# A change to a kernel

A Trainium2 kernel in raw Bass. Each change is traced through the code before it is run; then its result is given, and at the end why.

## The inputs

From the reference program:

~~~python
kernel_name = 'mk_gps_d1_gnn_r32_32dc75'
~~~

The reference program's inputs, by name, type and shape:

~~~text
x: float32 [96, 1024]
src: int32 [3072]
dst: int32 [3072]
edge_type_5: int32 [3072]
L0_gnn_edge_type_weights: float32 [4]
L0_gnn_wq: float32 [1024, 1024]
L0_gnn_bq: float32 [1024]
L0_gnn_wk: float32 [1024, 1024]
L0_gnn_bk: float32 [1024]
L0_gnn_wv: float32 [1024, 1024]
L0_gnn_bv: float32 [1024]
L0_gnn_wiq: float32 [1024, 1024]
L0_gnn_biq: float32 [1024]
L0_gnn_wik: float32 [1024, 1024]
L0_gnn_bik: float32 [1024]
L0_gnn_wiv: float32 [1024, 1024]
L0_gnn_biv: float32 [1024]
L0_gnn_wo: float32 [1024, 1024]
L0_gnn_bo: float32 [1024]
L0_mix_qkv_w: float32 [1024, 3072]
L0_mix_qkv_b: float32 [3072]
L0_mix_out_w: float32 [1024, 1024]
L0_mix_out_b: float32 [1024]
L0_mix_w1: float32 [1024, 128]
L0_mix_b1: float32 [128]
L0_mix_w2: float32 [128, 1024]
L0_mix_b2: float32 [1024]
L0_mix_g1: float32 [1024]
L0_mix_be1: float32 [1024]
L0_mix_g2: float32 [1024]
L0_mix_be2: float32 [1024]
L0_ffn_rhs: float32 [1024, 1024]
~~~

## The kernel

This version passes the check below. Parts that the changes do not touch are left out, as marked.

~~~python
from contextlib import ExitStack
import concourse.bass as bass
from concourse import mybir
F32 = mybir.dt.float32
BF16 = mybir.dt.bfloat16
I32 = mybir.dt.int32
ALU = mybir.AluOpType
ACT = mybir.ActivationFunctionType
AX = mybir.AxisListType
P = 128
N = 96
D = 1024
KT = D // P
H = 16
HD = D // H
E = 3072
EC = E // P
HALF = 512
TPB = KT // 2
LN_EPS = 1e-5
ATTN_EPS = 1e-6
ABSMAX_FLOOR = 1e-12
INT8_MAX = 127.0
ROUND = 1.5 * 2.0 ** 23
FAR = 1e30
DIGIT = 4
DIGIT0 = 80
ORDER = ["q", "mk", "mv", "mq", "k", "v", "q2", "ow", "k2", "v2", "w12", "wo"]
CHUNK = 2 * D
RING = 9
RHS_AFTER = 6
FIRST = {}
_n = 0
for _w in ORDER:
    FIRST[_w] = _n
    _n += 1 if _w == "w12" else 4
CHUNKS = _n
COLS = ["bq", "bk", "bv", "biq", "bik", "biv", "mqb", "mkb", "mvb", "outb", "g1", "be1", "g2", "be2"]
COL = {name: KT * i for i, name in enumerate(COLS)}
COL_B1 = KT * len(COLS)
NCOLS = COL_B1 + 1
def build(nc, x, weights, rhs, cols, rowbias, edge_cols, edge_rows, etw, out):
    assert CHUNKS % RING == 0
    with ExitStack() as ctx:
        sems = {}
        def ev(name):
            if name not in sems:
                sems[name] = ctx.enter_context(nc.semaphore(name))
            return sems[name]
        def sb(name, shape, dt=F32):
            return ctx.enter_context(nc.sbuf_tensor(name, shape, dt))
        ring = sb("ring", [P, RING, CHUNK])
        rhs_stage = sb("rhs_stage", [P, 2, CHUNK])
        rhs_q = sb("rhs_q", [P, 4, CHUNK], BF16)
        x_rows = sb("x_rows", [N, D])
        xn_rows = sb("xn_rows", [N, D])
        ln_rows = sb("ln_rows", [N, D])
        base_rows = sb("base_rows", [N, D])
        xnT = sb("xnT", [P, KT, N])
        lnT = sb("lnT", [P, KT, N])
        qT = sb("qT", [P, KT, N])
        kT = sb("kT", [P, KT, N])
        vT = sb("vT", [P, KT, N])
        mqT = sb("mqT", [P, KT, N])
        mkT = sb("mkT", [P, KT, N])
        mvT = sb("mvT", [P, KT, N])
        negT = sb("negT", [P, KT, N])
        expT = sb("expT", [P, KT, N])
        kf_rows = sb("kf_rows", [N, D])
        mv_rows = sb("mv_rows", [N, D])
        kvz = sb("kvz", [P, 2, KT, P])
        yT = sb("yT", [P, KT, N])
        late = sb("late", [P, E // 2 + EC * N // 2])
        cols_sb = sb("cols_sb", [P, NCOLS])
        rowb = sb("rowb", [2, D])
        hT = sb("hT", [P, N])
        ident = sb("ident", [P, P])
        identb = sb("identb", [P, P], BF16)
        upper = sb("upper", [P, P])
        blockm = sb("blockm", [P, P])
# ... lines 81 to 89 left out
        code = sb("code", [P, EC])
        is0 = sb("is0", [P, EC])
        junk = sb("junk", [P, P])
        dst_val = sb("dst_val", [P, EC, N], BF16)
        etw_sb = sb("etw_sb", [N, 4])
        sp_a = sb("sp_a", [N, 4])
        sp_b = sb("sp_b", [N, 4])
# ... lines 97 to 117 left out
        q8T = sb("q8T", [P, KT, N], BF16)
        eps = sb("eps", [N, 1])
        warm = sb("warm", [N, 1])
        y1T, owT = xnT, expT
        q2T, k2T, aT = mqT, mkT, vT
        y1_rows = kf_rows
        ln2_rows, ln2T = mv_rows, lnT
        probs = kvz[:, :, :, :].rearrange("p a b c -> p (a b c)")[0:N, 0:H * N].rearrange("p (h n) -> p h n", h=H)
        x1_rows, xl_rows = xn_rows, ln_rows
        q_rows = mv_rows[:, 0:D // 2].bitcast(BF16)
        probsT = late[0:N, 0:H * N].rearrange("p (h n) -> p h n", h=H)
        v2_rows = late[0:N, H * N:H * N + D]
        keyrow = late[0:2, 0:E // 2].bitcast(BF16)
        src_hot = late[:, E // 2:E // 2 + EC * N // 2].bitcast(BF16).rearrange("p (c n) -> p c n", c=EC)
        edge_row_i = rhs_q[:, :, :].rearrange("p a b -> p (a b)")[0:2, 0:2 * E].bitcast(I32)
        bank = [ctx.enter_context(nc.psum_tensor(f"bank{i}", [P, HALF], F32)) for i in range(8)]
        def slot(w, q):
            return ring[:, (FIRST[w] + q) % RING, :]
        def chunk_count(w, q):
            return FIRST[w] + q + 1
        def tiles(b):
            return bank[b][:, 0:TPB * N].rearrange("p (j n) -> p j n", j=TPB)
        def col(name, j0, j1):
            return cols_sb[:, COL[name] + j0:COL[name] + j1]
        def spread(ap, n):
            return ap.unsqueeze(2).to_broadcast([ap.shape[0], ap.shape[1], n])
        def group_heads(g):
            return range(8 * (g // 2) + g % 2, 8 * (g // 2) + 8, 2)
        block = ctx.enter_context(nc.Block())
        @block.sync
        def _(sp):
            sp.dma_start(x_rows[:, :], x).then_inc(ev("x_loaded"), 16)
            sp.dma_start(rowb[:, :], rowbias).then_inc(ev("rowb_loaded"), 16)
            for s in range(RING):
                sp.dma_start(ring[:, s, :], weights[s]).then_inc(ev(f"slot_full{s}"), 16)
            with sp.Fori(1, CHUNKS // RING) as r:
                for s in range(RING):
                    sp.wait_ge(ev("chunk_done"), r * RING + (s + 1 - RING))
                    sp.dma_start(ring[:, s, :], weights[bass.ds(r * RING + s, 1)].rearrange("a p n -> (a p) n"))\
                        .then_inc(ev(f"slot_full{s}"), 16)
            for h in range(2):
                sp.wait_ge(ev("out_ready"), h + 1)
                sp.dma_start(out[:, h * HALF:(h + 1) * HALF], x1_rows[:, h * HALF:(h + 1) * HALF])\
                    .then_inc(ev("out_stored"), 16)
            sp.wait_ge(ev("out_stored"), 32)
        @block.gpsimd
        def _(pool):
# ... lines 165 to 174 left out
            pool.iota(node_iota[:, :], [[1, N]], base=0, channel_multiplier=0,
                      allow_small_or_imprecise_dtypes=True).then_inc(ev("node_iota"), 1)
            pool.iota(digit_exp[:, :], [[DIGIT, EC]], base=DIGIT0, channel_multiplier=0).then_inc(ev("digit_exp"), 1)
            pool.wait_ge(ev("edge_rows_loaded"), 16)
            pool.tensor_copy(keyrow, edge_row_i).then_inc(ev("keyrow"), 1)
            pool.wait_ge(ev("edge_cols_loaded"), 16)
            pool.tensor_copy(edge_f[:, :, :], edge_i[:, :, :]).then_inc(ev("edge_f"), 1)
            pool.wait_ge(ev("x_loaded"), 16)
            pool.wait_ge(ev("rowbias_out"), 2)
            pool.tensor_tensor(base_rows[:, :], x_rows[:, :], base_rows[:, :], ALU.add).then_inc(ev("base0"), 1)
            pool.wait_ge(ev("chunk_done"), RHS_AFTER)
            for c in range(2):
                pool.dma_start(rhs_stage[:, c, :], rhs[c]).then_inc(ev(f"rhs_full{c}"), 16)
            for c in range(4):
                pool.wait_ge(ev("rhs_pmax"), c + 1)
                pool.partition_all_reduce(ramax[:, c % 2, :], ramax[:, c % 2, :], P,
                                          bass.bass_isa.ReduceOp.max).then_inc(ev("rhs_amax"), 1)
                if c + 2 < 4:
                    pool.wait_ge(ev("rhs_rounded"), c + 1)
                    pool.dma_start(rhs_stage[:, c % 2, :], rhs[c + 2]).then_inc(ev(f"rhs_full{c % 2}"), 16)
            pool.wait_ge(ev("base0"), 1)
            pool.wait_ge(ev("y1_rows"), 2)
            pool.tensor_tensor(base_rows[:, :], base_rows[:, :], y1_rows[:, :], ALU.add).then_inc(ev("base"), 1)
        @block.scalar
        def _(act):
            A = nc.scalar
            act.dma_start(edge_row_i, edge_rows).then_inc(ev("edge_rows_loaded"), 16)
            act.dma_start(edge_i[:, :, :], edge_cols).then_inc(ev("edge_cols_loaded"), 16)
            act.dma_start(cols_sb[:, :], cols).then_inc(ev("cols_loaded"), 16)
            act.dma_start(etw_sb[:, :], etw).then_inc(ev("etw_loaded"), 16)
            def deviation(i):
                act.wait_ge(ev("ln_stats"), i + 1)
                A.activation(sd[:, i:i + 1], mv[:, i, 1:2], ACT.Sqrt, bias=eps[:, :]).then_inc(ev("ln_sd"), 1)
            def add_bias(banks, h, dst, bias, name):
                for j in range(TPB * h, TPB * h + TPB):
                    ins = A.activation(dst[:, j, :], tiles(banks[h])[:, j % TPB, :], ACT.Identity,
                                       bias=col(bias, j, j + 1))
                ins.then_inc(ev(name), 1)
            def drain_T(w, banks, dst, bias, name):
                for h in range(2):
                    act.wait_ge(ev("chunk_done"), chunk_count(w, 2 * h + 1))
                    add_bias(banks, h, dst, bias, name)
            def copy_rows(dst, banks, ready, name):
                for h in range(2):
                    act.wait_ge(ev(ready), h + 1)
                    A.activation(dst[:, h * HALF:(h + 1) * HALF], bank[banks[h]][0:N, :], ACT.Copy).then_inc(ev(name), 1)
            def round_rhs(c):
                act.wait_ge(ev("rhs_scaled"), c + 1)
                st = rhs_stage[:, c % 2, :]
                A.activation(st, st, ACT.Copy, bias=ROUND).then_inc(ev("rhs_magic"), 1)
                act.wait_ge(ev("rhs_magic"), c + 1)
                A.activation(rhs_q[:, c, :], st, ACT.Copy, bias=-ROUND).then_inc(ev("rhs_rounded"), 1)
            act.wait_ge(ev("eps_set"), 1)
            A.activation(warm[:, :], eps[:, :], ACT.Sqrt).then_inc(ev("warm"), 1)
            deviation(0)
            act.wait_ge(ev("xn_tr"), 2)
            A.activation(xnT[:, TPB:KT, :], tiles(1), ACT.Copy).then_inc(ev("xnT_b"), 1)
            deviation(1)
            copy_rows(base_rows, (6, 7), "rowbias_ps", "rowbias_out")
            act.wait_ge(ev("etw_loaded"), 16)
            A.activation(sp_a[:, :], etw_sb[:, :], ACT.Abs).then_inc(ev("etw_abs"), 1)
            act.wait_ge(ev("etw_abs"), 1)
# ... lines 237 to 241 left out
            drain_T("mk", (0, 1), mkT, "mkb", "mkT")
            act.wait_ge(ev("mk_neg"), 1)
            A.activation(expT[:, :, :], negT[:, :, :], ACT.Exp).then_inc(ev("mk_exp"), 1)
            drain_T("mv", (2, 3), mvT, "mvb", "mvT")
            copy_rows(kf_rows, (4, 5), "kf_tr", "kf_rows")
            copy_rows(mv_rows, (6, 7), "mv_tr", "mv_rows")
            drain_T("mq", (0, 1), mqT, "mqb", "mqT")
            act.wait_ge(ev("mq_neg"), 1)
            A.activation(expT[:, :, :], negT[:, :, :], ACT.Exp).then_inc(ev("mq_exp"), 1)
            round_rhs(0)
            drain_T("k", (2, 3), kT, "bk", "kT")
            round_rhs(1)
            drain_T("v", (0, 1), vT, "bv", "vT")
            round_rhs(2)
            drain_T("q2", (2, 3), q2T, "biq", "q2T")
            round_rhs(3)
            drain_T("ow", (0, 1), owT, "outb", "owT")
            copy_rows(y1_rows, (4, 5), "y1_tr", "y1_rows")
            deviation(2)
            drain_T("k2", (2, 3), k2T, "bik", "k2T")
            for g in range(4):
                act.wait_ge(ev("scores_shifted"), g + 1)
                hs = group_heads(g)
                pg = probs[:, hs[0]:hs[-1] + 1:2, :]
                A.activation(pg, pg, ACT.Exp).then_inc(ev("probs_exp"), 1)
            act.wait_ge(ev("h_ps"), 1)
            A.activation(hT[:, :], bank[2][:, 0:N], ACT.Gelu, bias=cols_sb[:, COL_B1:COL_B1 + 1]).then_inc(ev("hT"), 1)
            act.wait_ge(ev("hT"), 1)
            A.activation(warm[:, :], eps[:, :], ACT.Sqrt).then_inc(ev("warm"), 1)
            act.wait_ge(ev("chunk_done"), chunk_count("v2", 3))
            for h in range(2):
                A.activation(v2_rows[:, h * HALF:(h + 1) * HALF], bank[h][0:N, :], ACT.Copy).then_inc(ev("v2_rows"), 1)
            for h in range(2):
                act.wait_ge(ev("pv_ps"), h + 1)
                add_bias((0, 1), h, aT, "biv", "aT")
            deviation(3)
# ... lines 278 to 285 left out
        def _(dve):
            V = nc.vector
# ... lines 288 to 304 left out
            def affine_T(banks, dst, g, b, ps_ready, name):
                for h in range(2):
                    js = slice(TPB * h, TPB * (h + 1))
                    dve.wait_ge(ev(ps_ready), h + 1)
                    V.tensor_tensor(dst[:, js, :], tiles(banks[h]), spread(col(g, js.start, js.stop), N), ALU.mult)\
                        .then_inc(ev(name + "_g"), 1)
                    dve.wait_ge(ev(name + "_g"), h + 1)
                    V.tensor_tensor(dst[:, js, :], dst[:, js, :], spread(col(b, js.start, js.stop), N), ALU.add)\
                        .then_inc(ev(name), 1)
            def features(src, neg, exp, ready, name):
                dve.wait_ge(ev(ready), 2)
                V.tensor_scalar(neg[:, :, :], src[:, :, :], 0.0, None, ALU.min).then_inc(ev(name + "_neg"), 1)
                dve.wait_ge(ev(name + "_exp"), 1)
                V.scalar_tensor_tensor(src[:, :, :], src[:, :, :], 0.0, exp[:, :, :], ALU.max, ALU.add)\
                    .then_inc(ev(name + "_feat"), 1)
# ... lines 320 to 332 left out
            V.tensor_copy(xnT[:, 0:TPB, :], tiles(0)).then_inc(ev("xnT_a"), 1)
# ... lines 334 to 345 left out
            V.tensor_tensor(code[:, :], etype, is0[:, :], ALU.add).then_inc(ev("code"), 1)
            dve.wait_ge(ev("code"), 1)
            dve.wait_ge(ev("digit"), 1)
            V.tensor_tensor(code[:, :], code[:, :], digit[:, :].bitcast(F32), ALU.mult).then_inc(ev("code"), 1)
            dve.wait_ge(ev("cols_loaded"), 16)
            affine_T((4, 5), lnT, "g1", "be1", "lnx_tr", "lnT")
            dve.wait_ge(ev("node_iota"), 1)
            iota_c = node_iota[:, :].unsqueeze(1).to_broadcast([P, EC, N])
            V.tensor_tensor(src_hot, iota_c, spread(esrc, N), ALU.is_equal).then_inc(ev("src_hot"), 1)
            V.tensor_tensor(dst_val[:, :, :], iota_c, spread(edst, N), ALU.is_equal).then_inc(ev("dst_hot"), 1)
            dve.wait_ge(ev("upper"), 1)
            dve.wait_ge(ev("keyc"), 1)
            for c in range(EC):
# ... lines 359 to 363 left out
                V.scalar_tensor_tensor(junk[:, :], bank[b][:, (c % TPB) * P:(c % TPB + 1) * P], keyc[:, c:c + 1],
                                       upper[:, :], ALU.is_equal, ALU.mult, accum_out=dup[:, c:c + 1])\
                    .then_inc(ev("dup"), 1)
            dve.wait_ge(ev("dup"), EC)
            V.scalar_tensor_tensor(code[:, :], dup[:, :], 0.0, code[:, :], ALU.is_equal, ALU.mult).then_inc(ev("code"), 1)
            dve.wait_ge(ev("code"), 3)
            dve.wait_ge(ev("dst_hot"), 1)
            V.tensor_tensor(dst_val[:, :, :], dst_val[:, :, :], spread(code[:, :], N), ALU.mult).then_inc(ev("dst_val"), 1)
            dve.wait_ge(ev("etw_ln"), 1)
            V.scalar_tensor_tensor(wmask[:, :], etw_sb[:, :], 0.0, sp_a[:, :], ALU.max, ALU.add).then_inc(ev("wmask"), 1)
            features(mkT, negT, expT, "mkT", "mk")
            dve.wait_ge(ev("mk_feat"), 1)
# ... lines 376 to 404 left out
            def max_rhs(c):
                dve.wait_ge(ev(f"rhs_full{c % 2}"), 16 * (c // 2 + 1))
                V.tensor_reduce(ramax[:, c % 2, :], rhs_stage[:, c % 2, :].rearrange("p (k n) -> p n k", k=KT),
                                AX.X, ALU.max, apply_absolute_value=True).then_inc(ev("rhs_pmax"), 1)
            def scale_rhs(c):
                st = rhs_stage[:, c % 2, :].rearrange("p (k n) -> p k n", k=KT)
                dve.wait_ge(ev("rhs_amax"), c + 1)
                sc = rscale[:, c * 256:(c + 1) * 256]
                V.tensor_scalar(sc, ramax[:, c % 2, :], ABSMAX_FLOOR, 1.0 / INT8_MAX, ALU.max, ALU.mult)\
                    .then_inc(ev("rhs_scale"), 1)
                dve.wait_ge(ev("rhs_scale"), c + 1)
                V.reciprocal(rinv[:, c % 2, :], sc).then_inc(ev("rhs_inv"), 1)
                dve.wait_ge(ev("rhs_inv"), c + 1)
                V.tensor_tensor(st, st, rinv[:, c % 2, :].unsqueeze(1).to_broadcast([P, KT, 256]), ALU.mult)\
                    .then_inc(ev("rhs_div"), 1)
                dve.wait_ge(ev("rhs_div"), c + 1)
                V.tensor_scalar(st, st, INT8_MAX, -INT8_MAX, ALU.min, ALU.max).then_inc(ev("rhs_scaled"), 1)
            max_rhs(0)
            max_rhs(1)
            scale_rhs(0)
            features(mqT, negT, expT, "mqT", "mq")
            dve.wait_ge(ev("z_sb"), 1)
            dve.wait_ge(ev("blockm"), 2)
            V.tensor_tensor(kvz[:, 1, :, :], blockm[:, :].unsqueeze(1).to_broadcast([P, KT, P]),
                            spread(z_sb[:, :], P), ALU.mult).then_inc(ev("kv"), 1)
            for h in range(2):
                dve.wait_ge(ev("kv_ps"), h + 1)
                V.tensor_tensor(kvz[:, 0, TPB * h:TPB * (h + 1), :], bank[4 + h][:, :].rearrange("p (j n) -> p j n", j=TPB),
                                blockm[:, :].unsqueeze(1).to_broadcast([P, TPB, P]), ALU.mult).then_inc(ev("kv"), 1)
            scale_rhs(1)
            for h in range(2):
                js = slice(TPB * h, TPB * (h + 1))
                dve.wait_ge(ev("den_ps"), h + 1)
                V.tensor_scalar(negT[:, js, :], tiles(6 + h), ATTN_EPS, None, ALU.max).then_inc(ev("den"), 1)
            dve.wait_ge(ev("den"), 2)
            V.reciprocal(negT[:, :, :], negT[:, :, :]).then_inc(ev("rden"), 1)
            dve.wait_ge(ev("rden"), 1)
            for h in range(2):
                js = slice(TPB * h, TPB * (h + 1))
                V.tensor_tensor(yT[:, js, :], tiles(4 + h), negT[:, js, :], ALU.mult).then_inc(ev("yT"), 1)
            for c in (2, 3):
                max_rhs(c)
                scale_rhs(c)
            for h in range(2):
                js = slice(TPB * h, TPB * (h + 1))
                dve.wait_ge(ev("owT"), h + 1)
                V.tensor_tensor(y1T[:, js, :], xnT[:, js, :], owT[:, js, :], ALU.add).then_inc(ev("y1T"), 1)
            layer_norm(2, y1_rows[:, :], ln2_rows[:, :], "y1_rows", (1, 2))
            affine_T((2, 3), ln2T, "g2", "be2", "ln2_tr", "ln2T")
            dve.wait_ge(ev("mask"), 4)
            def shift_scores(g):
                hs = group_heads(g)
                pg = probs[:, hs[0]:hs[-1] + 1:2, :]
# ... lines 458 to 479 left out
                shift_scores(g)
                normalise(g - 1)
            normalise(3)
            for g in range(4):
                hs = group_heads(g)
                dve.wait_ge(ev("probs_tr"), g + 1)
                V.tensor_copy(probsT[:, hs[0]:hs[-1] + 1:2, :], tiles(4 + g)[0:N, :, :]).then_inc(ev("probsT"), 1)
            dve.wait_ge(ev("base"), 1)
            for h in range(2):
                cs = slice(h * HALF, (h + 1) * HALF)
                dve.wait_ge(ev("wo_ps"), h + 1)
                V.tensor_tensor(x1_rows[:, cs], bank[2 + h][0:N, :], base_rows[:, cs], ALU.add).then_inc(ev("x1"), 1)
# ... lines 492 to 528 left out
        def _(pe):
            T = nc.tensor
            def chunk_arrived(w, q):
                c = FIRST[w] + q
                pe.wait_ge(ev(f"slot_full{c % RING}"), 16 * (c // RING + 1))
            def project_T(w, src, banks, q):
                chunk_arrived(w, q)
                for j in (2 * q, 2 * q + 1):
                    for k in range(KT):
                        ins = T.matmul(tiles(banks[j // TPB])[:, j % TPB, :],
                                       slot(w, q)[:, ((j % 2) * KT + k) * P:((j % 2) * KT + k + 1) * P],
                                       src[:, k, :], start=(k == 0), stop=(k == KT - 1))
                ins.then_inc(ev("chunk_done"), 1)
            def rows_to_T(src, banks, name):
                for h in range(2):
                    for j in range(TPB * h, TPB * h + TPB):
                        ins = T.transpose(tiles(banks[h])[:, j % TPB, :], src[:, j * P:(j + 1) * P], ident[0:N, 0:N])
                    ins.then_inc(ev(name), 1)
            def T_to_rows(src, banks, name):
                for h in range(2):
                    for j in range(TPB * h, TPB * h + TPB):
                        ins = T.transpose(bank[banks[h]][0:N, (j % TPB) * P:(j % TPB + 1) * P], src[:, j, :], ident[:, :])
                    ins.then_inc(ev(name), 1)
            def keys(r):
                pe.wait_ge(ev("rowbias_out"), 2)
                if r:
                    pe.wait_ge(ev("dup"), 8 * r)
                for b in range(2):
                    o = (2 * r + b) * HALF
                    T.matmul(bank[6 + b][:, :], keyw[:, :], keyrow[:, o:o + HALF], start=True, stop=True)\
                        .then_inc(ev("keys_ps"), 1)
# ... lines 560 to 575 left out
            keys(0)
            project_T("q", xnT, (2, 3), 2)
            project_T("q", xnT, (2, 3), 3)
            pe.wait_ge(ev("lnT"), 2)
            project_T("mk", lnT, (0, 1), 0)
            keys(1)
            project_T("mk", lnT, (0, 1), 1)
            project_T("mk", lnT, (0, 1), 2)
            keys(2)
            project_T("mk", lnT, (0, 1), 3)
            pe.wait_ge(ev("qT"), 2)
            project_T("mv", lnT, (2, 3), 0)
            project_T("mv", lnT, (2, 3), 1)
# ... lines 589 to 603 left out
            T_to_rows(mvT, (6, 7), "mv_tr")
            project_T("mq", lnT, (0, 1), 2)
            project_T("mq", lnT, (0, 1), 3)
            project_T("k", xnT, (2, 3), 0)
            project_T("k", xnT, (2, 3), 1)
            pe.wait_ge(ev("kf_rows"), 2)
            pe.wait_ge(ev("mv_rows"), 2)
            for j in range(KT):
                js = slice(j * P, (j + 1) * P)
                ins = T.matmul(bank[4 + j // TPB][:, (j % TPB) * P:(j % TPB + 1) * P], kf_rows[:, js], mv_rows[:, js],
                               start=True, stop=True)
                if j % TPB == TPB - 1:
                    ins.then_inc(ev("kv_ps"), 1)
            project_T("k", xnT, (2, 3), 2)
            project_T("k", xnT, (2, 3), 3)
            pe.wait_ge(ev("mqT"), 2)
            project_T("v", xnT, (0, 1), 0)
            pe.wait_ge(ev("kv"), 3)
            pe.wait_ge(ev("mq_feat"), 1)
            for what in range(2):
                for j in range(KT):
                    ins = T.matmul(tiles(4 + 2 * what + j // TPB)[:, j % TPB, :], kvz[:, what, j, :], mqT[:, j, :],
                                   start=True, stop=True)
                    if what == 1 and j % TPB == TPB - 1:
                        ins.then_inc(ev("den_ps"), 1)
            for q in range(1, 4):
                project_T("v", xnT, (0, 1), q)
            pe.wait_ge(ev("kT"), 2)
            for q in range(4):
                project_T("q2", qT, (2, 3), q)
            pe.wait_ge(ev("vT"), 2)
            pe.wait_ge(ev("yT"), 2)
            for q in range(4):
                project_T("ow", yT, (0, 1), q)
            pe.wait_ge(ev("q2T"), 2)
            project_T("k2", kT, (2, 3), 0)
            pe.wait_ge(ev("y1T"), 2)
            T_to_rows(y1T, (4, 5), "y1_tr")
            for q in range(1, 4):
                project_T("k2", kT, (2, 3), q)
            def project_rows(w, src, banks, q, start):
                chunk_arrived(w, q)
                for k in (2 * q, 2 * q + 1):
                    for h in range(2):
                        ins = T.matmul(bank[banks[h]][0:N, :], src[:, k, :],
                                       slot(w, q)[:, (k % 2) * D + h * HALF:(k % 2) * D + (h + 1) * HALF],
                                       start=start and k == 0, stop=(k == KT - 1), skip_group_check=True)
                ins.then_inc(ev("chunk_done"), 1)
            pe.wait_ge(ev("owT"), 2)
            project_rows("v2", vT, (0, 1), 0, True)
            pe.wait_ge(ev("k2T"), 2)
            pe.wait_ge(ev("y1_rows"), 2)
            for g in range(4):
                for i, h in enumerate(group_heads(g)):
# ... lines 658 to 720 left out
def kernel(**inputs):
# ... lines 722 to 738 left out
    weights = np.ascontiguousarray(np.concatenate([parts[w] for w in ORDER]))
# ... lines 740 to 755 left out
    aps = [nc.dram_tensor(n, v.shape, mybir.dt.from_np(v.dtype), kind="ExternalInput").ap() for n, v in arrays.items()]
    out = nc.dram_tensor("out_rows", (N, D), F32, kind="ExternalOutput").ap()
# ... lines 758 to 761 left out
~~~

## The check

Each version is built for the chip and then run in the instruction-level simulator with its race detector on. The run must end, and the outputs must be finite and agree with the reference within bounds. A version can fail by a data race, a semaphore race, a deadlock, NaN or inf, wrong values, a read of memory that it has not written, or a refusal by the build. The simulator fills memory that was never written with NaN and refuses most reads of bytes that still belong to an earlier tile. The race detector takes semaphore waits and drains, with what follows from them, as order. Queue order serves between TensorE's matmuls and transposes, except in the row-tile case below; on another engine it does not order a compute instruction's write after an earlier compute instruction's read, whatever the distance. It also counts as data races, when nothing orders them, two engines on one PSUM bank and 32-partition quadrant, reads included; two matmuls from different row tiles of one tiling mode into one bank and quadrant; and two Pool instructions in which different Q7 cores both read or both write the same 16 partitions, the cores being counted from each operand's start partition. A wait on an engine's compute instruction covers its earlier compute instructions. Most reads of SBUF or PSUM bytes last written under another tensor's name are refused, padding included.

## Change 1, to the kernel above

~~~diff
--- before.py
+++ after.py
@@ -4,6 +4,7 @@
 F32 = mybir.dt.float32
 BF16 = mybir.dt.bfloat16
 I32 = mybir.dt.int32
+F32R = mybir.dt.float32r
 ALU = mybir.AluOpType
 ACT = mybir.ActivationFunctionType
 AX = mybir.AxisListType
@@ -27,20 +28,24 @@
 DIGIT0 = 80
 ORDER = ["q", "mk", "mv", "mq", "k", "v", "q2", "ow", "k2", "v2", "w12", "wo"]
 CHUNK = 2 * D
-RING = 9
-RHS_AFTER = 6
+RING = 5
+SPLIT = ["k", "v", "q2", "ow", "k2"]
+PART_BUFS = 5
+RHS_ROUND = [3, 5, 6, 7]
 FIRST = {}
 _n = 0
 for _w in ORDER:
     FIRST[_w] = _n
     _n += 1 if _w == "w12" else 4
 CHUNKS = _n
+SPLIT0 = FIRST[SPLIT[0]]
+TILE = CHUNK // 2
 COLS = ["bq", "bk", "bv", "biq", "bik", "biv", "mqb", "mkb", "mvb", "outb", "g1", "be1", "g2", "be2"]
 COL = {name: KT * i for i, name in enumerate(COLS)}
 COL_B1 = KT * len(COLS)
 NCOLS = COL_B1 + 1
 def build(nc, x, weights, rhs, cols, rowbias, edge_cols, edge_rows, etw, out):
-    assert CHUNKS % RING == 0
+    assert all(FIRST[w] == SPLIT0 + 4 * i for i, w in enumerate(SPLIT))
     with ExitStack() as ctx:
         sems = {}
         def ev(name):
@@ -50,6 +55,9 @@
         def sb(name, shape, dt=F32):
             return ctx.enter_context(nc.sbuf_tensor(name, shape, dt))
         ring = sb("ring", [P, RING, CHUNK])
+        w_hi = sb("w_hi", [P, PART_BUFS, TILE], F32R)
+        w_lo = sb("w_lo", [P, PART_BUFS, TILE], F32R)
+        splitT = sb("splitT", [P, 2, KT, 2, N], F32R)
         rhs_stage = sb("rhs_stage", [P, 2, CHUNK])
         rhs_q = sb("rhs_q", [P, 4, CHUNK], BF16)
         x_rows = sb("x_rows", [N, D])
@@ -66,13 +74,9 @@
         mvT = sb("mvT", [P, KT, N])
         negT = sb("negT", [P, KT, N])
         expT = sb("expT", [P, KT, N])
-        kf_rows = sb("kf_rows", [N, D])
-        mv_rows = sb("mv_rows", [N, D])
         kvz = sb("kvz", [P, 2, KT, P])
-        yT = sb("yT", [P, KT, N])
         late = sb("late", [P, E // 2 + EC * N // 2])
         cols_sb = sb("cols_sb", [P, NCOLS])
-        rowb = sb("rowb", [2, D])
         hT = sb("hT", [P, N])
         ident = sb("ident", [P, P])
         identb = sb("identb", [P, P], BF16)
@@ -90,7 +94,6 @@
         code = sb("code", [P, EC])
         is0 = sb("is0", [P, EC])
         junk = sb("junk", [P, P])
-        dst_val = sb("dst_val", [P, EC, N], BF16)
         etw_sb = sb("etw_sb", [N, 4])
         sp_a = sb("sp_a", [N, 4])
         sp_b = sb("sp_b", [N, 4])
@@ -118,21 +121,36 @@
         q8T = sb("q8T", [P, KT, N], BF16)
         eps = sb("eps", [N, 1])
         warm = sb("warm", [N, 1])
-        y1T, owT = xnT, expT
-        q2T, k2T, aT = mqT, mkT, vT
+        kf_rows, mv_rows = ln_rows, xn_rows
+        yT, y1T, owT = mkT, xnT, expT
+        q2T, k2T, aT = mqT, negT, vT
         y1_rows = kf_rows
         ln2_rows, ln2T = mv_rows, lnT
         probs = kvz[:, :, :, :].rearrange("p a b c -> p (a b c)")[0:N, 0:H * N].rearrange("p (h n) -> p h n", h=H)
         x1_rows, xl_rows = xn_rows, ln_rows
-        q_rows = mv_rows[:, 0:D // 2].bitcast(BF16)
+        q_rows = late[0:N, 0:D // 2].bitcast(BF16)
         probsT = late[0:N, 0:H * N].rearrange("p (h n) -> p h n", h=H)
         v2_rows = late[0:N, H * N:H * N + D]
         keyrow = late[0:2, 0:E // 2].bitcast(BF16)
         src_hot = late[:, E // 2:E // 2 + EC * N // 2].bitcast(BF16).rearrange("p (c n) -> p c n", c=EC)
+        dst_val = rhs_stage[:, 0, 0:EC * N // 2].bitcast(BF16).rearrange("p (c n) -> p c n", c=EC)
+        rowb = kvz[:, 0, :, :].rearrange("p a b -> p (a b)")[0:2, :]
         edge_row_i = rhs_q[:, :, :].rearrange("p a b -> p (a b)")[0:2, 0:2 * E].bitcast(I32)
         bank = [ctx.enter_context(nc.psum_tensor(f"bank{i}", [P, HALF], F32)) for i in range(8)]
         def slot(w, q):
             return ring[:, (FIRST[w] + q) % RING, :]
+        def split_of(w):
+            return splitT[:, {"k": 0, "v": 0, "q2": 1, "ow": 0, "k2": 1}[w], :, :, :]
+        def split_tile(u):
+            return ring[:, (SPLIT0 + u // 2) % RING, (u % 2) * TILE:(u % 2 + 1) * TILE]
+        def low_on_pool(u):
+            return u % 3 == 2
+        def low_count(u):
+            return sum(low_on_pool(i) == low_on_pool(u) for i in range(u + 1))
+        def split_bank(s):
+            return (2, 3, 0, 1)[s % 4]
+        def products(s):
+            return bank[split_bank(s)][:, 0:4 * N].rearrange("p (j s n) -> p j s n", j=2, s=2)
         def chunk_count(w, q):
             return FIRST[w] + q + 1
         def tiles(b):
@@ -150,11 +168,24 @@
             sp.dma_start(rowb[:, :], rowbias).then_inc(ev("rowb_loaded"), 16)
             for s in range(RING):
                 sp.dma_start(ring[:, s, :], weights[s]).then_inc(ev(f"slot_full{s}"), 16)
-            with sp.Fori(1, CHUNKS // RING) as r:
-                for s in range(RING):
-                    sp.wait_ge(ev("chunk_done"), r * RING + (s + 1 - RING))
-                    sp.dma_start(ring[:, s, :], weights[bass.ds(r * RING + s, 1)].rearrange("a p n -> (a p) n"))\
-                        .then_inc(ev(f"slot_full{s}"), 16)
+            def load_rhs(c):
+                if c < 2:
+                    sp.wait_ge(ev("edge_ps"), 1)
+                else:
+                    sp.wait_ge(ev("rhs_rounded"), c - 1)
+                sp.dma_start(rhs_stage[:, c % 2, :], rhs[c]).then_inc(ev(f"rhs_full{c % 2}"), 16)
+            r0 = 1
+            for c, r1 in enumerate(RHS_ROUND):
+                with sp.Fori(r0, r1 + 1) as r:
+                    for s in range(RING):
+                        sp.wait_ge(ev("chunk_done"), r * RING + (s + 1 - RING))
+                        sp.dma_start(ring[:, s, :], weights[bass.ds(r * RING + s, 1)].rearrange("a p n -> (a p) n"))\
+                            .then_inc(ev(f"slot_full{s}"), 16)
+                load_rhs(c)
+                r0 = r1 + 1
+            for c in range(r0 * RING, CHUNKS):
+                sp.wait_ge(ev("chunk_done"), c + 1 - RING)
+                sp.dma_start(ring[:, c % RING, :], weights[c]).then_inc(ev(f"slot_full{c % RING}"), 16)
             for h in range(2):
                 sp.wait_ge(ev("out_ready"), h + 1)
                 sp.dma_start(out[:, h * HALF:(h + 1) * HALF], x1_rows[:, h * HALF:(h + 1) * HALF])\
@@ -175,26 +206,45 @@
             pool.iota(node_iota[:, :], [[1, N]], base=0, channel_multiplier=0,
                       allow_small_or_imprecise_dtypes=True).then_inc(ev("node_iota"), 1)
             pool.iota(digit_exp[:, :], [[DIGIT, EC]], base=DIGIT0, channel_multiplier=0).then_inc(ev("digit_exp"), 1)
-            pool.wait_ge(ev("edge_rows_loaded"), 16)
-            pool.tensor_copy(keyrow, edge_row_i).then_inc(ev("keyrow"), 1)
             pool.wait_ge(ev("edge_cols_loaded"), 16)
             pool.tensor_copy(edge_f[:, :, :], edge_i[:, :, :]).then_inc(ev("edge_f"), 1)
             pool.wait_ge(ev("x_loaded"), 16)
             pool.wait_ge(ev("rowbias_out"), 2)
             pool.tensor_tensor(base_rows[:, :], x_rows[:, :], base_rows[:, :], ALU.add).then_inc(ev("base0"), 1)
-            pool.wait_ge(ev("chunk_done"), RHS_AFTER)
-            for c in range(2):
-                pool.dma_start(rhs_stage[:, c, :], rhs[c]).then_inc(ev(f"rhs_full{c}"), 16)
-            for c in range(4):
+            pool.wait_ge(ev("code"), 3)
+            pool.wait_ge(ev("dst_hot"), 1)
+            pool.tensor_tensor(dst_val, dst_val, spread(code[:, :], N), ALU.mult).then_inc(ev("dst_val"), 1)
+            def low_acts(i, src, w):
+                pool.wait_ge(ev("acts_hi"), i + 1)
+                pool.tensor_tensor(split_of(w)[:, :, 1, :], src[:, :, :], split_of(w)[:, :, 0, :], ALU.subtract)\
+                    .then_inc(ev("acts_lo"), 1)
+            def low_weights(u0, u1):
+                for u in range(u0, u1):
+                    if low_on_pool(u):
+                        pool.wait_ge(ev("w_hi"), u + 1)
+                        pool.tensor_tensor(w_lo[:, u % PART_BUFS, :], split_tile(u), w_hi[:, u % PART_BUFS, :],
+                                           ALU.subtract).then_inc(ev("w_lo_pool"), 1)
+            def amax_rhs(c):
                 pool.wait_ge(ev("rhs_pmax"), c + 1)
                 pool.partition_all_reduce(ramax[:, c % 2, :], ramax[:, c % 2, :], P,
                                           bass.bass_isa.ReduceOp.max).then_inc(ev("rhs_amax"), 1)
-                if c + 2 < 4:
-                    pool.wait_ge(ev("rhs_rounded"), c + 1)
-                    pool.dma_start(rhs_stage[:, c % 2, :], rhs[c + 2]).then_inc(ev(f"rhs_full{c % 2}"), 16)
+            low_acts(0, xnT, "k")
+            low_weights(4, 6)
+            low_acts(1, qT, "q2")
+            low_weights(10, 12)
+            low_weights(16, 18)
+            amax_rhs(0)
+            low_acts(2, yT, "ow")
+            low_weights(22, 24)
+            low_acts(3, kT, "k2")
+            low_weights(28, 30)
+            amax_rhs(1)
+            low_weights(34, 36)
             pool.wait_ge(ev("base0"), 1)
             pool.wait_ge(ev("y1_rows"), 2)
             pool.tensor_tensor(base_rows[:, :], base_rows[:, :], y1_rows[:, :], ALU.add).then_inc(ev("base"), 1)
+            amax_rhs(2)
+            amax_rhs(3)
         @block.scalar
         def _(act):
             A = nc.scalar
@@ -224,12 +274,34 @@
                 A.activation(st, st, ACT.Copy, bias=ROUND).then_inc(ev("rhs_magic"), 1)
                 act.wait_ge(ev("rhs_magic"), c + 1)
                 A.activation(rhs_q[:, c, :], st, ACT.Copy, bias=-ROUND).then_inc(ev("rhs_rounded"), 1)
+            def drain_low(w, q, dst, bias):
+                act.wait_ge(ev("chunk_done"), chunk_count(w, q))
+                for j in range(2):
+                    t = 2 * q + j
+                    ins = A.activation(dst[:, t, :], products(FIRST[w] + q - SPLIT0)[:, j, 1, :], ACT.Identity,
+                                       bias=col(bias, t, t + 1))
+                ins.then_inc(ev("low_drained"), 1)
+            def high_acts(src, w):
+                A.activation(split_of(w)[:, :, 0, :], src[:, :, :], ACT.Copy).then_inc(ev("acts_hi"), 1)
+            def high_weights(u0, u1):
+                for u in range(u0, u1):
+                    c = SPLIT0 + u // 2
+                    act.wait_ge(ev(f"slot_full{c % RING}"), 16 * (c // RING + 1))
+                    if u >= PART_BUFS:
+                        last = u - PART_BUFS
+                        if last % 2:
+                            act.wait_ge(ev("chunk_done"), SPLIT0 + last // 2 + 1)
+                        else:
+                            act.wait_ge(ev("half_done"), last // 2 + 1)
+                    A.activation(w_hi[:, u % PART_BUFS, :], split_tile(u), ACT.Copy).then_inc(ev("w_hi"), 1)
             act.wait_ge(ev("eps_set"), 1)
             A.activation(warm[:, :], eps[:, :], ACT.Sqrt).then_inc(ev("warm"), 1)
             deviation(0)
             act.wait_ge(ev("xn_tr"), 2)
             A.activation(xnT[:, TPB:KT, :], tiles(1), ACT.Copy).then_inc(ev("xnT_b"), 1)
             deviation(1)
+            act.wait_ge(ev("edge_rows_loaded"), 16)
+            A.activation(keyrow, edge_row_i, ACT.Copy).then_inc(ev("keyrow"), 1)
             copy_rows(base_rows, (6, 7), "rowbias_ps", "rowbias_out")
             act.wait_ge(ev("etw_loaded"), 16)
             A.activation(sp_a[:, :], etw_sb[:, :], ACT.Abs).then_inc(ev("etw_abs"), 1)
@@ -242,23 +314,68 @@
             drain_T("mk", (0, 1), mkT, "mkb", "mkT")
             act.wait_ge(ev("mk_neg"), 1)
             A.activation(expT[:, :, :], negT[:, :, :], ACT.Exp).then_inc(ev("mk_exp"), 1)
+            act.wait_ge(ev("xnT_a"), 1)
+            act.wait_ge(ev("xnT_b"), 1)
+            high_acts(xnT, "k")
+            act.wait_ge(ev("qT"), 2)
+            high_acts(qT, "q2")
             drain_T("mv", (2, 3), mvT, "mvb", "mvT")
+            high_weights(0, 2)
+            high_weights(2, 4)
             copy_rows(kf_rows, (4, 5), "kf_tr", "kf_rows")
             copy_rows(mv_rows, (6, 7), "mv_tr", "mv_rows")
+            high_weights(4, 6)
             drain_T("mq", (0, 1), mqT, "mqb", "mqT")
             act.wait_ge(ev("mq_neg"), 1)
             A.activation(expT[:, :, :], negT[:, :, :], ACT.Exp).then_inc(ev("mq_exp"), 1)
+            high_weights(6, 8)
+            drain_low("k", 0, kT, "bk")
+            high_weights(8, 10)
+            drain_low("k", 1, kT, "bk")
+            high_weights(10, 12)
+            drain_low("k", 2, kT, "bk")
+            high_weights(12, 14)
+            drain_low("k", 3, kT, "bk")
+            high_weights(14, 16)
+            drain_low("v", 0, vT, "bv")
+            high_weights(16, 18)
+            drain_low("v", 1, vT, "bv")
+            high_weights(18, 20)
+            drain_low("v", 2, vT, "bv")
+            high_weights(20, 22)
+            drain_low("v", 3, vT, "bv")
+            act.wait_ge(ev("yT"), 2)
+            act.wait_ge(ev("chunk_done"), chunk_count("v", 3))
+            high_acts(yT, "ow")
+            high_weights(22, 24)
+            drain_low("q2", 0, q2T, "biq")
+            high_weights(24, 26)
+            drain_low("q2", 1, q2T, "biq")
+            high_weights(26, 28)
             round_rhs(0)
-            drain_T("k", (2, 3), kT, "bk", "kT")
-            round_rhs(1)
-            drain_T("v", (0, 1), vT, "bv", "vT")
-            round_rhs(2)
-            drain_T("q2", (2, 3), q2T, "biq", "q2T")
-            round_rhs(3)
-            drain_T("ow", (0, 1), owT, "outb", "owT")
+            drain_low("q2", 2, q2T, "biq")
+            high_weights(28, 30)
+            drain_low("q2", 3, q2T, "biq")
+            act.wait_ge(ev("kT"), 4)
+            act.wait_ge(ev("chunk_done"), chunk_count("q2", 3))
+            high_acts(kT, "k2")
+            high_weights(30, 32)
+            drain_low("ow", 0, owT, "outb")
+            high_weights(32, 34)
+            drain_low("ow", 1, owT, "outb")
+            high_weights(34, 36)
+            drain_low("ow", 2, owT, "outb")
+            high_weights(36, 38)
+            drain_low("ow", 3, owT, "outb")
+            high_weights(38, 40)
+            drain_low("k2", 0, k2T, "bik")
+            drain_low("k2", 1, k2T, "bik")
             copy_rows(y1_rows, (4, 5), "y1_tr", "y1_rows")
             deviation(2)
-            drain_T("k2", (2, 3), k2T, "bik", "k2T")
+            drain_low("k2", 2, k2T, "bik")
+            drain_low("k2", 3, k2T, "bik")
+            round_rhs(1)
+            round_rhs(2)
             for g in range(4):
                 act.wait_ge(ev("scores_shifted"), g + 1)
                 hs = group_heads(g)
@@ -271,6 +388,7 @@
             act.wait_ge(ev("chunk_done"), chunk_count("v2", 3))
             for h in range(2):
                 A.activation(v2_rows[:, h * HALF:(h + 1) * HALF], bank[h][0:N, :], ACT.Copy).then_inc(ev("v2_rows"), 1)
+            round_rhs(3)
             for h in range(2):
                 act.wait_ge(ev("pv_ps"), h + 1)
                 add_bias((0, 1), h, aT, "biv", "aT")
@@ -347,12 +465,12 @@
             dve.wait_ge(ev("code"), 1)
             dve.wait_ge(ev("digit"), 1)
             V.tensor_tensor(code[:, :], code[:, :], digit[:, :].bitcast(F32), ALU.mult).then_inc(ev("code"), 1)
-            dve.wait_ge(ev("cols_loaded"), 16)
-            affine_T((4, 5), lnT, "g1", "be1", "lnx_tr", "lnT")
             dve.wait_ge(ev("node_iota"), 1)
             iota_c = node_iota[:, :].unsqueeze(1).to_broadcast([P, EC, N])
             V.tensor_tensor(src_hot, iota_c, spread(esrc, N), ALU.is_equal).then_inc(ev("src_hot"), 1)
-            V.tensor_tensor(dst_val[:, :, :], iota_c, spread(edst, N), ALU.is_equal).then_inc(ev("dst_hot"), 1)
+            dve.wait_ge(ev("cols_loaded"), 16)
+            affine_T((4, 5), lnT, "g1", "be1", "lnx_tr", "lnT")
+            V.tensor_tensor(dst_val, iota_c, spread(edst, N), ALU.is_equal).then_inc(ev("dst_hot"), 1)
             dve.wait_ge(ev("upper"), 1)
             dve.wait_ge(ev("keyc"), 1)
             for c in range(EC):
@@ -366,9 +484,6 @@
                     .then_inc(ev("dup"), 1)
             dve.wait_ge(ev("dup"), EC)
             V.scalar_tensor_tensor(code[:, :], dup[:, :], 0.0, code[:, :], ALU.is_equal, ALU.mult).then_inc(ev("code"), 1)
-            dve.wait_ge(ev("code"), 3)
-            dve.wait_ge(ev("dst_hot"), 1)
-            V.tensor_tensor(dst_val[:, :, :], dst_val[:, :, :], spread(code[:, :], N), ALU.mult).then_inc(ev("dst_val"), 1)
             dve.wait_ge(ev("etw_ln"), 1)
             V.scalar_tensor_tensor(wmask[:, :], etw_sb[:, :], 0.0, sp_a[:, :], ALU.max, ALU.add).then_inc(ev("wmask"), 1)
             features(mkT, negT, expT, "mkT", "mk")
@@ -419,38 +534,86 @@
                     .then_inc(ev("rhs_div"), 1)
                 dve.wait_ge(ev("rhs_div"), c + 1)
                 V.tensor_scalar(st, st, INT8_MAX, -INT8_MAX, ALU.min, ALU.max).then_inc(ev("rhs_scaled"), 1)
-            max_rhs(0)
-            max_rhs(1)
-            scale_rhs(0)
+            def low_weights(u0, u1):
+                for u in range(u0, u1):
+                    if not low_on_pool(u):
+                        dve.wait_ge(ev("w_hi"), u + 1)
+                        V.tensor_tensor(w_lo[:, u % PART_BUFS, :], split_tile(u), w_hi[:, u % PART_BUFS, :],
+                                        ALU.subtract).then_inc(ev("w_lo_dve"), 1)
+            def drain_split(w, q, dst, name):
+                s = FIRST[w] + q - SPLIT0
+                dve.wait_ge(ev("low_drained"), s + 1)
+                V.tensor_tensor(dst[:, 2 * q:2 * q + 2, :], products(s)[:, :, 0, :], dst[:, 2 * q:2 * q + 2, :], ALU.add)\
+                    .then_inc(ev(name), 1)
+            def take_kv(h):
+                dve.wait_ge(ev("kv_ps"), h + 1)
+                V.tensor_tensor(kvz[:, 0, TPB * h:TPB * (h + 1), :], bank[4 + h][:, :].rearrange("p (j n) -> p j n", j=TPB),
+                                blockm[:, :].unsqueeze(1).to_broadcast([P, TPB, P]), ALU.mult).then_inc(ev("kv"), 1)
+            def attend(h):
+                js = slice(TPB * h, TPB * (h + 1))
+                dve.wait_ge(ev("den_ps"), h + 1)
+                V.tensor_scalar(negT[:, js, :], tiles(6 + h), ATTN_EPS, None, ALU.max).then_inc(ev("den"), 1)
+                dve.wait_ge(ev("den"), h + 1)
+                V.reciprocal(negT[:, js, :], negT[:, js, :]).then_inc(ev("rden"), 1)
+                dve.wait_ge(ev("rden"), h + 1)
+                V.tensor_tensor(yT[:, js, :], tiles(4 + h), negT[:, js, :], ALU.mult).then_inc(ev("yT"), 1)
+            def add_xn(h):
+                js = slice(TPB * h, TPB * (h + 1))
+                dve.wait_ge(ev("owT"), 2 * h + 2)
+                V.tensor_tensor(y1T[:, js, :], xnT[:, js, :], owT[:, js, :], ALU.add).then_inc(ev("y1T"), 1)
+            low_weights(0, 2)
+            low_weights(2, 4)
             features(mqT, negT, expT, "mqT", "mq")
             dve.wait_ge(ev("z_sb"), 1)
             dve.wait_ge(ev("blockm"), 2)
             V.tensor_tensor(kvz[:, 1, :, :], blockm[:, :].unsqueeze(1).to_broadcast([P, KT, P]),
                             spread(z_sb[:, :], P), ALU.mult).then_inc(ev("kv"), 1)
-            for h in range(2):
-                dve.wait_ge(ev("kv_ps"), h + 1)
-                V.tensor_tensor(kvz[:, 0, TPB * h:TPB * (h + 1), :], bank[4 + h][:, :].rearrange("p (j n) -> p j n", j=TPB),
-                                blockm[:, :].unsqueeze(1).to_broadcast([P, TPB, P]), ALU.mult).then_inc(ev("kv"), 1)
+            low_weights(6, 8)
+            drain_split("k", 0, kT, "kT")
+            drain_split("k", 1, kT, "kT")
+            take_kv(0)
+            take_kv(1)
+            low_weights(8, 10)
+            drain_split("k", 2, kT, "kT")
+            low_weights(12, 14)
+            drain_split("k", 3, kT, "kT")
+            low_weights(14, 16)
+            drain_split("v", 0, vT, "vT")
+            attend(0)
+            drain_split("v", 1, vT, "vT")
+            low_weights(18, 20)
+            attend(1)
+            drain_split("v", 2, vT, "vT")
+            low_weights(20, 22)
+            drain_split("v", 3, vT, "vT")
+            max_rhs(0)
+            drain_split("q2", 0, q2T, "q2T")
+            low_weights(24, 26)
+            scale_rhs(0)
+            drain_split("q2", 1, q2T, "q2T")
+            low_weights(26, 28)
+            drain_split("q2", 2, q2T, "q2T")
+            drain_split("q2", 3, q2T, "q2T")
+            max_rhs(1)
+            low_weights(30, 32)
+            drain_split("ow", 0, owT, "owT")
             scale_rhs(1)
-            for h in range(2):
-                js = slice(TPB * h, TPB * (h + 1))
-                dve.wait_ge(ev("den_ps"), h + 1)
-                V.tensor_scalar(negT[:, js, :], tiles(6 + h), ATTN_EPS, None, ALU.max).then_inc(ev("den"), 1)
-            dve.wait_ge(ev("den"), 2)
-            V.reciprocal(negT[:, :, :], negT[:, :, :]).then_inc(ev("rden"), 1)
-            dve.wait_ge(ev("rden"), 1)
-            for h in range(2):
-                js = slice(TPB * h, TPB * (h + 1))
-                V.tensor_tensor(yT[:, js, :], tiles(4 + h), negT[:, js, :], ALU.mult).then_inc(ev("yT"), 1)
-            for c in (2, 3):
-                max_rhs(c)
-                scale_rhs(c)
-            for h in range(2):
-                js = slice(TPB * h, TPB * (h + 1))
-                dve.wait_ge(ev("owT"), h + 1)
-                V.tensor_tensor(y1T[:, js, :], xnT[:, js, :], owT[:, js, :], ALU.add).then_inc(ev("y1T"), 1)
+            drain_split("ow", 1, owT, "owT")
+            low_weights(32, 34)
+            drain_split("ow", 2, owT, "owT")
+            add_xn(0)
+            low_weights(36, 38)
+            drain_split("ow", 3, owT, "owT")
+            add_xn(1)
+            drain_split("k2", 0, k2T, "k2T")
+            low_weights(38, 40)
+            drain_split("k2", 1, k2T, "k2T")
+            drain_split("k2", 2, k2T, "k2T")
+            drain_split("k2", 3, k2T, "k2T")
+            max_rhs(2)
             layer_norm(2, y1_rows[:, :], ln2_rows[:, :], "y1_rows", (1, 2))
             affine_T((2, 3), ln2T, "g2", "be2", "ln2_tr", "ln2T")
+            scale_rhs(2)
             dve.wait_ge(ev("mask"), 4)
             def shift_scores(g):
                 hs = group_heads(g)
@@ -485,6 +648,8 @@
                 dve.wait_ge(ev("probs_tr"), g + 1)
                 V.tensor_copy(probsT[:, hs[0]:hs[-1] + 1:2, :], tiles(4 + g)[0:N, :, :]).then_inc(ev("probsT"), 1)
             dve.wait_ge(ev("base"), 1)
+            max_rhs(3)
+            scale_rhs(3)
             for h in range(2):
                 cs = slice(h * HALF, (h + 1) * HALF)
                 dve.wait_ge(ev("wo_ps"), h + 1)
@@ -539,6 +704,20 @@
                                        slot(w, q)[:, ((j % 2) * KT + k) * P:((j % 2) * KT + k + 1) * P],
                                        src[:, k, :], start=(k == 0), stop=(k == KT - 1))
                 ins.then_inc(ev("chunk_done"), 1)
+            def project_split(w, q, bank_free, count):
+                s = FIRST[w] + q - SPLIT0
+                acts = split_of(w)
+                pe.wait_ge(ev(bank_free), count)
+                for j in range(2):
+                    u = 2 * s + j
+                    pe.wait_ge(ev("w_lo_pool" if low_on_pool(u) else "w_lo_dve"), low_count(u))
+                    for k in range(KT):
+                        ks = slice(k * P, (k + 1) * P)
+                        T.matmul(products(s)[:, j, :, :], w_hi[:, u % PART_BUFS, ks], acts[:, k, :, :],
+                                 start=(k == 0), stop=False, skip_group_check=True)
+                        ins = T.matmul(products(s)[:, j, 0, :], w_lo[:, u % PART_BUFS, ks], acts[:, k, 0, :],
+                                       start=False, stop=(k == KT - 1), skip_group_check=True)
+                    ins.then_inc(ev("chunk_done" if j else "half_done"), 1)
             def rows_to_T(src, banks, name):
                 for h in range(2):
                     for j in range(TPB * h, TPB * h + TPB):
@@ -576,13 +755,12 @@
             keys(0)
             project_T("q", xnT, (2, 3), 2)
             project_T("q", xnT, (2, 3), 3)
+            keys(1)
             pe.wait_ge(ev("lnT"), 2)
             project_T("mk", lnT, (0, 1), 0)
-            keys(1)
-            project_T("mk", lnT, (0, 1), 1)
-            project_T("mk", lnT, (0, 1), 2)
             keys(2)
-            project_T("mk", lnT, (0, 1), 3)
+            for q in range(1, 4):
+                project_T("mk", lnT, (0, 1), q)
             pe.wait_ge(ev("qT"), 2)
             project_T("mv", lnT, (2, 3), 0)
             project_T("mv", lnT, (2, 3), 1)
@@ -604,8 +782,9 @@
             T_to_rows(mvT, (6, 7), "mv_tr")
             project_T("mq", lnT, (0, 1), 2)
             project_T("mq", lnT, (0, 1), 3)
-            project_T("k", xnT, (2, 3), 0)
-            project_T("k", xnT, (2, 3), 1)
+            pe.wait_ge(ev("acts_lo"), 1)
+            project_split("k", 0, "mvT", 2)
+            project_split("k", 1, "mvT", 2)
             pe.wait_ge(ev("kf_rows"), 2)
             pe.wait_ge(ev("mv_rows"), 2)
             for j in range(KT):
@@ -614,10 +793,9 @@
                                start=True, stop=True)
                 if j % TPB == TPB - 1:
                     ins.then_inc(ev("kv_ps"), 1)
-            project_T("k", xnT, (2, 3), 2)
-            project_T("k", xnT, (2, 3), 3)
-            pe.wait_ge(ev("mqT"), 2)
-            project_T("v", xnT, (0, 1), 0)
+            project_split("k", 2, "mqT", 2)
+            project_split("k", 3, "mqT", 2)
+            project_split("v", 0, "kT", 1)
             pe.wait_ge(ev("kv"), 3)
             pe.wait_ge(ev("mq_feat"), 1)
             for what in range(2):
@@ -627,20 +805,20 @@
                     if what == 1 and j % TPB == TPB - 1:
                         ins.then_inc(ev("den_ps"), 1)
             for q in range(1, 4):
-                project_T("v", xnT, (0, 1), q)
-            pe.wait_ge(ev("kT"), 2)
+                project_split("v", q, "kT", q + 1)
+            pe.wait_ge(ev("acts_lo"), 2)
             for q in range(4):
-                project_T("q2", qT, (2, 3), q)
-            pe.wait_ge(ev("vT"), 2)
-            pe.wait_ge(ev("yT"), 2)
+                project_split("q2", q, "vT", q + 1)
+            pe.wait_ge(ev("acts_lo"), 3)
             for q in range(4):
-                project_T("ow", yT, (0, 1), q)
-            pe.wait_ge(ev("q2T"), 2)
-            project_T("k2", kT, (2, 3), 0)
+                project_split("ow", q, "q2T", q + 1)
+            pe.wait_ge(ev("acts_lo"), 4)
+            project_split("k2", 0, "owT", 1)
+            project_split("k2", 1, "owT", 2)
             pe.wait_ge(ev("y1T"), 2)
             T_to_rows(y1T, (4, 5), "y1_tr")
-            for q in range(1, 4):
-                project_T("k2", kT, (2, 3), q)
+            for q in range(2, 4):
+                project_split("k2", q, "owT", q + 1)
             def project_rows(w, src, banks, q, start):
                 chunk_arrived(w, q)
                 for k in (2 * q, 2 * q + 1):
@@ -649,9 +827,8 @@
                                        slot(w, q)[:, (k % 2) * D + h * HALF:(k % 2) * D + (h + 1) * HALF],
                                        start=start and k == 0, stop=(k == KT - 1), skip_group_check=True)
                 ins.then_inc(ev("chunk_done"), 1)
-            pe.wait_ge(ev("owT"), 2)
+            pe.wait_ge(ev("k2T"), 4)
             project_rows("v2", vT, (0, 1), 0, True)
-            pe.wait_ge(ev("k2T"), 2)
             pe.wait_ge(ev("y1_rows"), 2)
             for g in range(4):
                 for i, h in enumerate(group_heads(g)):
~~~

### Trace

1. The diff in order.
 - Constants: adds `F32R`; `RING` 9→5; `SPLIT`, `PART_BUFS = 5`, `RHS_ROUND`, `SPLIT0`, `TILE = 1024`.
 - Allocations: adds `w_hi`, `w_lo`, `splitT`; drops `kf_rows`, `mv_rows`, `yT`, `rowb`, `dst_val` as own tensors.
 - Aliases: `kf_rows`→`ln_rows`, `mv_rows`→`xn_rows`, `yT`→`mkT`, `k2T`→`negT`, `q_rows` into `late`, `dst_val` into `rhs_stage`, `rowb` into `kvz`.
 - Helpers: `split_of`, `split_tile`, `low_on_pool`, `low_count`, `split_bank` (banks 2, 3, 0, 1), `products`.
 - Sync: loops over ring rounds and takes over the rhs loads.
 - Pool: `dst_val` multiply, `low_acts`, `low_weights`, `amax_rhs`; semaphores `acts_lo`, `w_lo_pool`.
 - Scalar: `keyrow`, `high_acts`, `high_weights`, `drain_low`; semaphores `acts_hi`, `w_hi`, `low_drained`.
 - Vector: `low_weights` (`w_lo_dve`), `drain_split`, reordered rhs and attention work.
 - Tensor: `project_split` with `half_done`, moved `keys`, new bank waits.

2. Space. Per partition, additions are 2·5·1024·4 = 40960 and 2·8·2·96·4 = 12288, together 53248. Removals are ring 4·8192 = 32768, row buffers 8192, `yT` 3072, `rowb` 4096, `dst_val` 4608, together 52736. Growth is 512 bytes. The full total includes unprinted allocations and cannot be formed.

3. Ring loads. `CHUNKS` = 45 and `SPLIT0` = 16. Rounds 1–3 load chunks 5–19, then rhs 0; rounds 4–5 load 20–29, then rhs 1; round 6 loads 30–34, then rhs 2; round 7 loads 35–39, then rhs 3; the tail loads 40–44. Can rhs 3 block the ring? It waits `rhs_rounded` 2, from `round_rhs(1)`, which follows the drain of chunk 35. Chunk 35 is issued in round 7, ahead of that wait. The load schedule alone forms no cycle. Chunk 18, in slot 3, waits `chunk_done` 14, so it precedes the split phase without trouble.

4. PSUM banks of the split phase. s=0 and s=1 use banks 2 and 3 after `mvT` 2; s=2 and s=3 use banks 0 and 1 after `mqT` 2; s=4 returns to bank 2 after `kT` 1. A middle trip, s=10, uses bank 0 and waits `vT` 3, the drain of s=6 in bank 0. The last, s=19, uses bank 1 and waits `owT` 4, the drain of s=15. `drain_split` waits `low_drained`, so the Scalar and Vector reads of one bank are also separated.

5. Accumulation in one bank. Does `start` for j=1 spoil j=0? The Trainium skill's PSUM page says such a start clears the written-bits of the bank over the output's quadrants and leaves the data. The j=0 sums are finished by then, so they survive. The free sizes are 192 and 96 fp32, and 2·192 = 384 fits in 512.

6. Reuse of part buffers. `high_weights` for u=5 has `last` = 0 and waits `half_done` 1; u=6 has `last` = 1 and waits `chunk_done` 17; u=39 has `last` = 34 and waits `half_done` 18. These counts match `project_split`. A `w_lo` writer waits `w_hi`, and therefore the PE use five tiles earlier. Reuse is ordered.

7. Who writes every `w_lo` tile? The split is `return u % 3 == 2`. This assigns Pool u = 2, 5, 8, 11, 14, 17 and so on, with Vector taking the others.
 - Pool calls `low_weights(4, 6)`, `(10, 12)`, `(16, 18)`, `(22, 24)`, `(28, 30)`, `(34, 36)`. Filtered, these produce only u = 5, 11, 17, 23, 29, 35.
 - Vector calls `(0, 2)`, `(2, 4)`, `(6, 8)`, `(8, 10)`, `(12, 14)` and onward to `(38, 40)`. The first calls produce u = 0, 1, 3, 6, 7, 9, 12, 13.
 - Tile u=2 belongs to Pool, but no Pool call covers it; `low_weights(2, 4)` on Vector skips it. Tile u=4 belongs to Vector, but no Vector call covers it. The same happens every six tiles, at 8, 10, 14, 16 and on to 38.

8. Does PE stop at u=2 or pass? `project_split("k", 0, ...)` uses u=0 and u=1, with `w_lo_dve` 1 and 2 supplied by Vector. After u=0 it increments `half_done`. For u=2, `low_count(2)` = 1, so PE waits `w_lo_pool` ≥ 1. The first Pool increment comes from u=5. That needs `w_hi` 6, and Scalar's `high_weights(4, 6)` needs chunk 18 and `half_done` 1 only. Its preceding `copy_rows` waits `kf_tr` and `mv_tr`; the printed `mv_tr` issue is ahead of the split, while the issue point of `kf_tr` lies in unchanged left-out lines. Pool then writes `w_lo[:, 0, :]` and increments. PE's wait is met by the wrong tile.

9. What does PE read next? `w_lo[:, u % PART_BUFS, ks]` with u=2 is buffer 2. Vector wrote buffers 0, 1 and 3; Pool wrote buffer 0. The first possible writer of buffer 2 is Vector at u=7, which waits `w_hi` 8. Scalar forms that tile only after `half_done` 2, and PE gives that after completing u=2. Buffer 2 therefore has no earlier write on any schedule, and `w_lo` is a new tensor with no alias to fill it. The second matmul of k=0 reads bytes never written, which the simulator holds as NaN.

10. What would follow if execution continued? At u=5, `low_count(5)` = 2. The second Pool increment is u=11, needing `w_hi` 12; Scalar's u=11 has `last` = 6 and waits `half_done` 4. PE gives that only at u=6, behind u=5. PE, Scalar and Pool would hold each other. This cycle is certain too, but it stands three tiles after the read in step 9.

11. Remaining aliases. `dst_val` shares `rhs_stage` slot 0, and `load_rhs(0)` waits `edge_ps`; its increment is in left-out lines. `yT` over `mkT` comes after the `z_sb` and `kv_ps` waits. `k2T` over `negT` follows `yT` through `acts_lo` 3. `y1_rows` over `ln_rows` follows the `kv_ps` consumers. `high_acts` reuse of `splitT` half 0 waits `chunk_done` of v 3, and half 1 waits that of q2 3. `ramax` slot reuse is ordered through `rhs_rounded` and the next `rhs_full`. None of the printed lines puts an earlier fault here.

12. Two faults come from one mismatch between `u % 3 == 2` and call ranges laid out by pairs of tiles: an unwritten operand at u=2 and a circular wait at u=5. The first is met earlier and on every schedule. The forecast is a read of never-written `w_lo` buffer 2 by TensorE; a report of the resulting NaN, or of the later hang, is the nearest alternative.

Verdict before the run: it reads memory that it has not written, or goes out of bounds (chance of passing: 2 in 100).

### Result

The version read memory that it had not written, or went out of bounds.

~~~text
RuntimeError: Attempt to read data for sbuf tensor w_lo (id: 8) accessed memory that's uninitialized
~~~

## Trying a fix

Step 7 found this, and step 9 its first read: the message names `w_lo`, whose buffer 2 no call fills before u=2. With the call ranges left as they are, the mending must give tiles 4, 5, 10, 11 to Pool and the other pairs to Vector; `low_on_pool` is one line serving every call and `low_count`.

~~~diff
--- before.py
+++ after.py
@@ -145,5 +145,5 @@
             return ring[:, (SPLIT0 + u // 2) % RING, (u % 2) * TILE:(u % 2 + 1) * TILE]
         def low_on_pool(u):
-            return u % 3 == 2
+            return u // 2 % 3 == 2
         def low_count(u):
             return sum(low_on_pool(i) == low_on_pool(u) for i in range(u + 1))
~~~

Pool's six ranges now hold exactly the pairs with `u // 2 % 3 == 2`, and Vector's fourteen ranges hold the rest, so all 40 tiles are written in the order that `low_count` counts. The cycle of step 10 goes too: u=4 and u=5 give `w_lo_pool` 1 and 2 with only `half_done` 1 behind them. No space changes. What remains is a fault in aliases or left-out lines that the early stop hid; the printed waits show none. Chance of passing: 88 in 100.

The patched version deadlocked.

~~~text
DeadlockException: Deadlock detected!
simulate(): machine quiescent with 31 timeline(s) still parked — deadlock:
  core 0 I-210: parked on SemWait { wait: SyncWait { sync_type: semaphore, id: 111, ant_name: Some("rhs_rounded"), wait_mode: sem_ge_imm, wait_value: Some(2), wait_reg: None }, receive_overhead_ns: 0 }
  core 0 I-2151: parked on SemWait { wait: SyncWait { sync_type: semaphore, id: 222, ant_name: Some("k2T"), wait_mode: sem_ge_imm, wait_value: Some(4), wait_reg: None }, receive_overhead_ns: 12 }
  core 0 I-2319: parked on DeviceAcquire { device: Engine { engine: Pool, component: WAIT_STAGE }, role: OTHER, parts: DeviceParts { mask: 65535, mode: 0 } }
  core 0 I-2357: parked on DeviceAcquire { device: Engine { engine: Activation, component: WAIT_STAGE }, role: OTHER, parts: DeviceParts { mask: 65535, mode: 0 } }
[cut]
~~~

### A second try, on top of the first

The unwritten read of `w_lo` is gone; a circular wait that it hid now shows. The list, cut after four of 31 timelines, has `k2T` 4 and `rhs_rounded` 2 waiting: the tensor engine after its `k2` chunks, and sync in `load_rhs(3)`. On Scalar, `deviation(2)` waits `ln_stats` 3 ahead of `drain_low("k2", 2, ...)`. Those statistics likely come from Vector's `layer_norm(2, ...)`, which the change placed behind `drain_split("k2", 2, ...)`; that waits `low_drained` 19, given by Scalar behind `deviation(2)`. Thus `k2T` stops at 2, and `round_rhs(1)` never runs. The Scalar order must match Vector's: both last `k2` drains before `deviation(2)`. Moving that call shifts only one wait and leaves Vector's order alone.

~~~diff
--- before.py
+++ after.py
@@ -372,7 +372,7 @@
             drain_low("k2", 1, k2T, "bik")
             copy_rows(y1_rows, (4, 5), "y1_tr", "y1_rows")
-            deviation(2)
             drain_low("k2", 2, k2T, "bik")
             drain_low("k2", 3, k2T, "bik")
+            deviation(2)
             round_rhs(1)
             round_rhs(2)
~~~

Scalar now gives `low_drained` 19 and 20 before it waits for `ln_stats` 3, so Vector passes its `k2` drains and `max_rhs(2)`, whose load needs only `rhs_rounded` 1, and reaches the layer norm. `k2T` 4 frees the tensor engine, and `round_rhs(1)` frees sync for the tail. The new risk is `round_rhs(2)` waiting behind `scale_rhs(2)` and the `ln2_tr` transposes, whose issue lines are left out, or a late alias race. Chance of passing: 83 in 100.

The patched version passed the check.

The pass confirms that both patches cure their faults; the patched version was not run on a chip. Nothing of the change is given up. By the printed waits, Vector's `layer_norm(2, ...)` ahead of `drain_split("k2", 2, ...)` would be another way (not run). Its tie to `ln_stats` was inferred from left-out lines; that moving `deviation(2)` alone ended the deadlock bears it out. "tiles 4, 5, 10, 11 to Pool": also 16, 17, 22, 23, 28, 29, 34, 35. "shifts only one wait": the Sqrt activation moves too. "the printed waits show none": the printed `deviation(2)` wait mattered.

## Why change 1 failed

A tile is made only when the ranges of the engine that owns it contain it; both the owner and the count come from `low_on_pool`. Before the change TensorE read the weights straight from the ring after `slot_full`, with no second maker.

The second fault is one of order. When two engines serve each other in turn, each must issue its steps in an order that the other's allows. Before the change Scalar alone drained `k2`, so Vector reached its layer norm without waiting for those drains.

A chip would be harmed by the first fault (not run): the matmul would use stale SBUF bytes as low weights, and by the printed waits TensorE would then stop at tile 5.

The trace in hindsight. The forecast was right about the failing version. Steps 7 to 9 decided it and hold. Step 9 stops at tile 2; tile 4 has the same fault, since Vector's tile 6 supplies the fourth `w_lo_dve` increment while buffer 4 is unwritten. The cycle in step 10 holds, though Scalar would already stop at tile 10, which waits `chunk_done` 19, given only after tile 5. That hang is not run, and the patched version does not have it.

The trace missed the circular wait between Scalar's `deviation(2)` and Vector's `k2` drains, so step 12's two faults were not all. Steps 8 and 11 leaned partly on left-out lines (`kf_tr`, `edge_ps`). The pass of the patched version leaves no fault that this check sees in the aliases.

To carry over. Where work is divided between engines by a filter inside range calls, list for each engine the indices its ranges leave after the filter, and check that together they cover every tile. A counting semaphore can be met by another tile's increment, so a satisfied wait does not show that the needed buffer was written. Then compare the order in which each pair of engines waits for and serves the other, to the end of the kernel: a first fault can hide a circular wait far behind it.
